# A change to a kernel

A Trainium2 kernel in raw Bass. Each change is traced through the code before it is run; then its result is given, and at the end why.

## The inputs

The reference program's inputs, by name, type and shape:

~~~text
x: float32 [6250, 256]
src: int32 [206250]
dst: int32 [206250]
edge_weight1: float32 [206250, 1]
L0_gnn_Wq: float32 [256, 256]
L0_gnn_bq: float32 [256]
L0_gnn_Wk: float32 [256, 256]
L0_gnn_bk: float32 [256]
L0_gnn_Wv: float32 [256, 256]
L0_gnn_bv: float32 [256]
L0_gnn_Wo: float32 [256, 256]
L0_gnn_bo: float32 [256]
L0_mix_w_qkv: float32 [1536, 256]
L0_mix_w_out: float32 [256, 512]
L0_mix_b_out: float32 [256]
L0_ffn_gate_w: float32 [256, 8]
L0_ffn_gate_b: float32 [8]
L0_ffn_w1: float32 [8, 256, 1024]
L0_ffn_b1: float32 [8, 1024]
L0_ffn_w2: float32 [8, 1024, 256]
L0_ffn_b2: float32 [8, 256]
~~~

## The kernel

This version passes the check below. Parts that the changes do not touch are left out, as marked.

~~~python
import concourse.bass as bass
from concourse import mybir
from contextlib import ExitStack
N = 6250
NT = 49
NP = NT * 128
E = 206250
NB = 1612
NBP = 1664
EP = NBP * 128
D = 256
H = 8
C = 977
CP = 1024
CE = 978
J = 8
RING = 6
ROW = 520
BLK = 64
MB = 72
TW = 5
HR = 258
XW = 514
BATCHES = ((0, 2), (2, 4), (4, 5), (5, 6), (6, 7))
MIX = 16
AUX = 8
CH = 300
QI = 320
WIDE = 50 * QI + 4 * J * ROW
WAIT_ROWS = 21
PER_TILE = 3
PUMP = 2
EPS = 1e-5
BIG = 1e30
class Sem:
    def __init__(self, handle):
        self.h = handle
        self.n = 0
    def inc(self, ins, k=1):
        ins.then_inc(self.h, k)
        self.n += k
        return (self, self.n)
class Waits:
    def __init__(self):
        self.seen = {}
    def __call__(self, eng, *tokens):
        for tok in tokens:
            if tok is None:
                continue
            s, v = tok
            key = (id(eng), id(s))
            if self.seen.get(key, 0) < v:
                eng.wait_ge(s.h, v)
                self.seen[key] = v
def gps_layer_kernel(nc, x, src, dst, wall, ball, wmix, wqm, wout, wo, bo, b_out, gate_w, gate_b, w1, b1, w2, b2, out):
# ... lines 56 to 61 left out
    ALU = mybir.AluOpType
    ACT = mybir.ActivationFunctionType
    AX = mybir.AxisListType
    V, S, T, G, Y = nc.vector, nc.scalar, nc.tensor, nc.gpsimd, nc.sync
    ctx = ExitStack()
    with ctx:
        sems = {}
        def sem(name):
            sems[name] = Sem(ctx.enter_context(nc.semaphore(name)))
            return sems[name]
        A = ctx.enter_context(nc.sbuf_tensor("arena", [128, 53008 - WIDE], f32))
        with nc.sbuf_tensor("lead0", [128, 11776], f32) as _, nc.sbuf_tensor("row_halves", [128, 1024], f32r) as HX, \
                nc.sbuf_tensor("lead1", [128, 3200], f32) as _, nc.sbuf_tensor("front_halves", [128, 4352], f32r) as HF, \
                nc.sbuf_tensor("lead2", [128, 9792], f32) as _, nc.sbuf_tensor("rear_halves", [128, 2496], f32r) as HB:
            pass
        with nc.sbuf_tensor("halves", [128, WIDE], f32r) as HL:
            pass
        R12 = ctx.enter_context(nc.sbuf_tensor("wide", [128, WIDE], f32))
        top = [0]
        def take(n):
            top[0] += n
            assert top[0] <= 53008 - WIDE, top[0]
            return A[:, top[0] - n:top[0]]
        def r3(ap, b):
            return ap.rearrange("p (a b) -> p a b", b=b)
        def dram(name, shape, dt=f32):
            return nc.dram_tensor(name, shape, dt, kind="Internal").ap()
        ps = [ctx.enter_context(nc.psum_tensor(f"ps{i}", [128, 512], f32)) for i in range(8)]
# ... lines 90 to 99 left out
        def v(ins):
            return sv.inc(ins)
        def a(ins):
            return sa.inc(ins)
        def g(ins):
            return sg.inc(ins)
        def dma(eng, o, i, s, **kw):
            return s.inc(eng.dma_start(o, i, **kw), 16)
        def product(o, pairs, first=True, last=True):
            for i, (l, r) in enumerate(pairs):
                m = T.matmul(o, l, r, start=(first and i == 0), stop=(last and i == len(pairs) - 1))
            return m
        R0 = take(12544)
        R1 = R12[:, 0:50 * QI]
        R2 = R12[:, 50 * QI:WIDE]
        R3 = take(3848 + TW * (CH + 2) // 2)
        IDX = R12[:, WIDE - 3200:WIDE]
        xnT = R0.rearrange("p (t k n) -> p t k n", k=2, n=128)
# ... lines 118 to 123 left out
        M = r3(M_flat, 256)
# ... lines 125 to 151 left out
        def temp(n):
            pre[0] += n
            assert pre[0] <= 2048
            return R3[:, pre[0] - n:pre[0]]
# ... lines 156 to 192 left out
        def load_x(grp, q=Y):
            b = grp % 3
            if grp < 6:
                r = x[grp * 896:(grp + 1) * 896, :].rearrange("(t p) d -> p t d", p=128)
                return dma(q, xbuf[b], r, s_x[b])
            r = x[grp * 896:grp * 896 + 768, :].rearrange("(t p) d -> p t d", p=128)
            dma(q, xbuf[b][:, 0:6, :], r, s_x[b])
            return dma(q, xbuf[b][0:N - 48 * 128, 6, :], x[48 * 128:N, :], s_x[b])
        t_x = {0: load_x(0, S)}
        s_w = sem("s_w")
        W = r3(R2[:, 0:1536], 768)
# ... lines 204 to 244 left out
        def spread(xt, js):
            for i in js:
                last = v(V.bn_stats(st[:, 6 * i:6 * i + 6], xt[:, i, :]))
            wait(V, last)
            for i in js:
                v(V.bn_aggr(mv[:, 2 * i:2 * i + 2], st[:, 6 * i:6 * i + 6]))
        def inverse_root(o, i, eps=None):
            wait(S, a(S.activation(o, i, ACT.Ln, bias=epsc if eps is None else eps)))
            return a(S.activation(o, o, ACT.Exp, scale=-0.5))
        def root(n):
            wait(S, (sv, sv.n))
            return inverse_root(rs[:, 0:n], r3(mv, 2)[:, 0:n, 1])
        def center(xt, i, o=None):
            wait(V, (sv, sv.n))
            o = xt if o is None else o
            return v(V.tensor_scalar(out=o[:, i, :], in0=xt[:, i, :], scalar1=mv[:, 2 * i:2 * i + 1],
                                     scalar2=rs[:, i:i + 1], op0=ALU.subtract, op1=ALU.mult))
        def norm(xt, n, o=None):
            spread(xt, range(n))
            wait(V, root(n))
            for i in range(n):
                last = center(xt, i, o)
            return last
# ... lines 268 to 324 left out
        QUARTERS = [(0, 13), (13, 26), (26, 39), (39, 50)]
        more = [None]
        t_kv = []
        def pump(n=1):
            for _ in range(n):
                if more[0] is not None and next(more[0], "end") == "end":
                    more[0] = None
        def take_rows(t_blk):
            wait(G, t_blk, t_ed)
            for c in range(50):
                s_row.inc(G.indirect_dma_start(out=rows[:, c, :], out_offset=None, in_=dst_d,
                                               in_offset=bass.IndirectOffsetOnAxis(ap=blki[:, c:c + 1], axis=0)), 16)
                if c % PER_TILE == PER_TILE - 1:
                    yield
        def take_own(t_rp):
            wait(G, t_rp, t_src)
            for c in range(NT):
                t_own = s_ix.inc(G.indirect_dma_start(out=own[c // 32][:, c % 32, :], out_offset=None, in_=src_d,
                                                      in_offset=bass.IndirectOffsetOnAxis(ap=rpc[:, c:c + 1], axis=1)), 16)
                if c % PER_TILE == PER_TILE - 1:
                    yield
            wait(Y, t_own)
            ids_of = q_d.rearrange("(p c) d -> p c d", c=NT)
            dma(Y, ids_of[:, 0:32, 256:QI], own[0].bitcast(f32), s_own)
            t_own_.append(dma(Y, ids_of[:, 32:NT, 256:QI], own[1].bitcast(f32), s_own))
        fetching = [None]
        def fetch_some(*behind):
            if fetching[0] is not None:
                wait(G, *behind)
                if next(fetching[0], "end") == "end":
                    fetching[0] = None
# ... lines 356 to 449 left out
            def spread_values(q):
                c0, c1 = QUARTERS[q]
                c1 = min(c1, NT)
                n = c1 - c0
                wait(V, (sv, sv.n))
                t = v(V.tensor_tensor(high[:, 0:n, :], iota[:, 0:NT].unsqueeze(1).to_broadcast([128, n, NT]),
                                      part_f[:, c0:c1].unsqueeze(2).to_broadcast([128, n, NT]), ALU.is_equal))
                wait(V, t, found.get(q - 2))
                spread_to[q] = v(V.tensor_tensor(spreadv[q % 2][:, 0:n, :, :], high[:, 0:n, :].unsqueeze(2).to_broadcast([128, n, 3, NT]),
                                                 vals[:, c0:c1, :].unsqueeze(3).to_broadcast([128, n, 3, NT]), ALU.mult))
                yield
            def place(q):
                c0, c1 = QUARTERS[q]
                c1 = min(c1, NT)
                wait(T, spread_to[q])
                for c in range(c0, c1):
                    m = T.matmul(sorted_[:, 0:3 * NT], low[:, c, :], spreadv[q % 2][:, c - c0, :, :].rearrange("p c n -> p (c n)"),
                                 start=(c == 0), stop=(c == NT - 1))
                    if c - c0 == (c1 - c0) // 2:
                        sp.inc(m)
                        yield
                found[q] = sp.inc(m)
# ... lines 472 to 487 left out
        rpc = temp(50).bitcast(i32)
        ind = temp(CH)
        nth = R3[:, 32:32 + CH]
        nrow, last_, few = R3[0:1, 2560:2560 + CH], R3[0:1, 2976:2976 + CH + 4], R3[0:1, 3400:3400 + NT]
        spot = R3[0:1, 2048:2048 + CH]
        tabC = R3[0:1, 3848:3848 + TW * (CH + 2) // 2].bitcast(i16).rearrange("p (c w) -> p c w", w=TW)
        tabF = R3[0:1, 3848:3848 + TW * (CH + 2) // 2].bitcast(u16)
        t_rg = [None]
        def tables(t_tb, digit):
# ... lines 497 to 511 left out
            for c in range(NT):
                (s_q0 if c < RING else s_q).inc(G.indirect_dma_start(out=qi[:, c, :], out_offset=None, in_=q_d,
                                                                     in_offset=bass.IndirectOffsetOnAxis(ap=permS[:, c:c + 1], axis=0)), 16)
            yield
            wait(T, t_ds)
# ... lines 517 to 539 left out
            for i in range(1, 3):
                n_ = min(128, CH - 128 * i)
                t_i = v(V.tensor_scalar(out=nth[:, 128 * i:128 * i + n_], in0=iota[:, 0:n_], scalar1=128.0 * i, scalar2=None, op0=ALU.add))
            t_z_ = v(V.memset(nsl, 0))
            yield
# ... lines 545 to 562 left out
            for i in range(3):
                made_.append(sp.inc(T.matmul(ps[5 + i][0:1, 0:CH], cf[:, i:i + 1], ind[0:50, :], start=True, stop=True)))
            v(V.tensor_scalar(out=mtmp[0:1, 0:NT], in0=mtmp[0:1, 0:NT], scalar1=0.0, scalar2=None, op0=ALU.max))
            wait(V, (sv, sv.n))
# ... lines 567 to 570 left out
            wait(V, made_[0])
            t = v(V.scalar_tensor_tensor(out=nrow, in0=nth[0:1, :], scalar=-8.0, in1=ps[5][0:1, 0:CH], op0=ALU.mult, op1=ALU.add))
            wait(T, t)
            made_.append(sp.inc(T.matmul(ps[5][0:1, 0:CH], cf[:, 3:4], ind[0:50, :], start=True, stop=True)))
            wait(V, t, made_[1])
            v(V.memset(last_[:, 0:4], 0.0))
            v(V.tensor_scalar(out=nrow, in0=nrow, scalar1=0.0, scalar2=8.0, op0=ALU.max, op1=ALU.min))
            t = v(V.scalar_tensor_tensor(out=spot, in0=nth[0:1, :], scalar=8.0, in1=ps[6][0:1, 0:CH], op0=ALU.mult, op1=ALU.add))
            wait(V, t)
            v(V.memset(nrow[:, 0:RING], float(J)))
            t = v(V.tensor_scalar(out=spot, in0=spot, scalar1=float((NT + 1) * BLK - J), scalar2=None, op0=ALU.min))
            yield
            wait(V, t, made_[2])
            v(V.tensor_scalar(out=tabC[:, 1:CH + 1, 1], in0=spot, scalar1=float(MB) / BLK, scalar2=None, op0=ALU.mult))
            v(V.tensor_scalar(out=tabC[:, 0:CH - 1, 3], in0=ps[7][0:1, 1:CH], scalar1=float(QI // BLK), scalar2=None, op0=ALU.mult))
            t = v(V.tensor_scalar(out=spot, in0=spot, scalar1=256.0, scalar2=None, op0=ALU.add))
            wait(V, t, made_[3])
            v(V.scalar_tensor_tensor(out=tabC[:, 0:CH - RING, 4], in0=ps[7][0:1, RING:CH], scalar=float(QI // BLK - 1),
                                     in1=spot[:, RING:CH], op0=ALU.mult, op1=ALU.add))
            t_f6 = v(V.scalar_tensor_tensor(out=mtmp[0:1, 58:58 + RING], in0=ps[7][0:1, 0:RING], scalar=float(QI // BLK - 1),
                                            in1=spot[:, 0:RING], op0=ALU.mult, op1=ALU.add))
            t = v(V.tensor_tensor(last_[:, 4:CH + 4], nth[0:1, :], ps[5][0:1, 0:CH], ALU.is_equal))
            wait(V, t, t_f6)
            v(V.tensor_copy(nsl[0:1, 52:52 + RING], mtmp[0:1, 58:58 + RING]))
            yield
            v(V.tensor_copy(tabC[:, 1:CH + 1, 2], last_[:, 0:CH]))
            v(V.tensor_copy(rowsT[0:1, 1:CH + 1], nrow))
            t = v(V.tensor_scalar(out=nrow, in0=nrow, scalar1=16.0, scalar2=None, op0=ALU.mult))
            wait(V, t)
            for i in range(RING):
                b_ = nrow.rearrange("p (n k) -> p k n", k=RING)[:, i, :]
                v(V.tensor_tensor_scan(tabC[:, 0:CH, 0].rearrange("p (n k) -> p k n", k=RING)[:, i, :], b_, b_, 0.0, ALU.add, ALU.bypass))
            yield
            wait(V, (sv, sv.n))
# ... lines 605 to 645 left out
        def mix_mean():
            wait(V, t_w2)
            t = v(V.tensor_reduce(mean, wmx.rearrange("p k (g d) -> p (k g) d", d=64), AX.X, ALU.add))
            wait(V, t)
            return v(V.tensor_scalar(out=mean, in0=mean, scalar1=1.0 / 64, scalar2=None, op0=ALU.mult))
        def center_s(xt, i, t_nm):
            wait(S, t_nm)
            return a(S.activation(xt[:, i, :], xt[:, i, :], ACT.Identity, bias=nmr[:, i:i + 1], scale=rs[:, i:i + 1]))
# ... lines 654 to 685 left out
                    pump()
                if t > 0:
                    tiles = [t - 1]
                else:
                    tiles = []
                if t == NT - 1:
                    tiles.append(t)
                for u in tiles:
                    b0, b1_ = ps[2 * (u % 2)], ps[2 * (u % 2) + 1]
                    wait(T, t_lo[u], t_bias.get(u - 2), t_W)
                    for b_, c0, n in ((b0, 0, 512), (b1_, 512, 256)):
                        m = product(b_[:, 0:n], [(xq[u % 2][:, i, k * 128:(k + 1) * 128], w[:, k, c0:c0 + n]) for k in range(2)
                                                 for i, w in ((0, wh), (0, wl), (1, wh))])
                    t_mm[u] = tm = sp.inc(m)
                    fetch_some(tm)
                    wait(V, tm, t_st[u % 3])
                    v(V.tensor_tensor(stage[u % 3][:, 0:256], b0[:, 0:256], bal[:, 0:256], ALU.add))
                    v(V.tensor_tensor(stv[u % 3][:, :, 0:32], r3(b0[:, 256:512], 32), r3(bal[:, 256:512], 32), ALU.add))
                    t_bias[u] = v(V.tensor_tensor(stage[u % 3][:, 520:776], b1_[:, 0:256], bal[:, 512:768], ALU.add))
                    wait(Y, t_bias[u])
                    dma(Y, kv_d[u * 128:(u + 1) * 128, :], stage[u % 3][:, 0:ROW], s_st[u % 3])
                    t_st[u % 3] = dma(Y, q_d[u * 128:(u + 1) * 128, 0:256], stage[u % 3][:, ROW:ROW + 256], s_st[u % 3])
                    if 16 <= u < 32:
                        i = u - 16
                        wait(Y, t_em)
                        t_hz = dma(Y, hb_d[i * 512:(i + 1) * 512, :].rearrange("(p j) d -> p (j d)", p=128), empty, s_hz)
                    if u == 0:
                        more[0] = ranks()
                    if u == 42:
                        t_wm = mix_mean()
                    pump()
            if grp + 3 < 7:
                if grp + 3 == 6:
                    wait(V, t_tp[grp * 7 + 6])
                    wait(Y, v(V.memset(xbuf[0][:, 6, :], 0.0)))
                wait(Y, t_tp[grp * 7 + 6])
                t_x[grp + 3] = load_x(grp + 3)
            wait(Y, t_xT[grp * 7 + 6])
            dma(Y, xn_d[grp * 896:(grp + 1) * 896, :].rearrange("(t p) d -> p t d", p=128), r3(R0[:, grp * 1792:(grp + 1) * 1792], 256), s_xn)
        while fetching[0] is not None:
            fetch_some()
        t_kv += t_st
        while more[0] is not None:
            pump()
        wait(V, (s_xn, s_xn.n), t_wm)
        V.memset(st[:, 16:17], 64 * EPS)
        t_wm = v(V.tensor_tensor(W0.rearrange("p k (g d) -> p (k g) d", d=64), wmx.rearrange("p k (g d) -> p (k g) d", d=64),
                                 mean.unsqueeze(2).to_broadcast([128, 32, 64]), ALU.subtract))
        e_fr = sem("e_fr").h
        def grant(n, *tokens):
            wait(T, *tokens)
            for _ in range(n):
                T.nop().then_inc(e_fr, 1)
        grant(RING - 1, t_bias[NT - 1], *t_st, (s_xn, s_xn.n), t_wm)
        kvb = [b.rearrange("p (j n) -> p j n", n=ROW) for b in
               [z[:, i * J * ROW:(i + 1) * J * ROW] for z, i in ((R2, 0), (R0, 0), (R0, 1), (R2, 2), (R2, 3), (R2, 1))]]
        kvv = [b[:, :, 256:ROW].rearrange("p j (h e) -> p j h e", e=33) for b in kvb]
        prod = R3[:, 0:2048]
        slow, kvs, q_row, o_row = prod[:, 0:256], prod[:, 256:256 + ROW], prod[:, 776:776 + QI], prod[:, 1096:1352]
        sp_ = R0[:, 12416:12512]
        mo = [R0[:, 11392:11648], *means]
        aT = r3(R0[:, 11648:11904], 128)
        acc3 = acc.rearrange("p (h e) -> p h e", e=33)
        psE = [ps[0], ps[1], ps[5]]
        xm = [R0[:, 8320 + 512 * i:8576 + 512 * i] for i in range(RING)]
        xr = [R0[:, 8576 + 512 * i:8832 + 512 * i] for i in range(RING)]
        brow = R0[0:1, 11904:12416]
        xw_ = [r3(b, 128) for b in (R0[:, 10368:10624], R0[:, 10624:10880], R1[:, NT * QI:NT * QI + 256])]
        raw = R0[:, 10880:11392]
        wq_s, wou_s = r3(R0[:, 8320:9344], 256), r3(R0[:, 9344:10368], 256)
        T1 = R0[:, 10368:11392]
        dsb = R0[:, 11904:12416]
        kv_sb = [M_flat, dsb]
        k_ps, v_ps = ps[4][:, 0:256], ps[4][:, 256:512]
        ssq, rr_, eps64 = st[:, 0:8], st[:, 8:16], st[:, 16:17]
        xm3 = [r3(b, 128) for b in xm]
        S_ps = S_sb
        S3 = S_ps.rearrange("p (j h) -> p j h", h=8)
        p_ps = ps[3][:, 0:8 * J]
        p3 = p_ps.rearrange("p (j h) -> p j h", h=8)
        D3 = Db.rearrange("p (j h) -> p j h", h=8)
        q_ps = ps[2][:, 0:256]
        qsf = R1
        ixf = R1.bitcast(i32)
        mkf = R3[:, 2048:2048 + (NT + 1) * MB // 2].bitcast(bf16)
        base_ps = [ps[4][:, 0:256], ps[7][:, 0:256]]
        def esem(n):
            return sem("e_" + n).h
        e_arr = [esem(f"arr{i}") for i in range(RING)]
        e_d, e_e, e_pv, e_sc, e_al, e_dm = [esem(n) for n in ("d", "e", "pv", "sc", "al", "dm")]
        e_prod, e_red, e_mask, e_max, e_n0, e_n1, e_n2, e_n3 = [esem(n) for n in
            ("prod", "red", "mask", "max", "n0", "n1", "n2", "n3")]
        e_fin, e_tp, e_at, e_wo, e_ao = [esem(n) for n in ("fin", "tp", "at", "wo", "ao")]
        e_x, e_bs = [[esem(f"{n}{i}") for i in range(RING)] for n in ("x", "bs")]
        e_xs, e_ix, e_i0, e_go, e_q = [esem(n) for n in ("xs", "ix", "i0", "go", "q")]
        e_bp, e_bc, e_br = [esem(n) for n in ("bp", "bc", "br")]
        e_kv, e_ke, e_k1, e_k2, e_k3, e_ks, e_kz, e_dz, e_wm = [esem(n) for n in
            ("kv", "ke", "k1", "k2", "k3", "ks", "kz", "dz", "wm")]
        e_xw = [esem(f"xw{i}") for i in range(3)]
        s_ag = sem("s_ag")
        e_so, e_si, e_sa, e_sd, e_se, e_sl, e_sg, e_s1 = [esem(n) for n in ("so", "si", "sa", "sd", "se", "sl", "sg", "s1")]
        l_fin, l_tp, l_at, l_wo, l_ao, l_sc = [esem(n) for n in ("lfin", "ltp", "lat", "lwo", "lao", "lsc")]
        loop = ExitStack()
        block = loop.enter_context(nc.Block())
        def regs(e, pre, names, init):
            out_ = []
            for n, i in zip(names, init):
                r = e.alloc_register(pre + n)
                e.reg_mov(r, i)
                out_.append(r)
            return out_
        def val(e, r, hi=1 << 24):
            return e.snap(r, min_val=0, max_val=hi)
        UNITS = 2 * NT
        def aligned(e, kind, end, hint=False):
            return nc.Fori(0, end, engines=(kind,))
        def rounds(e, pre, body, step, between, aux=AUX, kind=None):
            def turns(end, hint=False):
                return aligned(e, kind, end, hint) if kind is not None else e.Fori(0, end)
            (cnt_,) = regs(e, pre, ["cnt"], [1])
            e.reg_load(cnt_, nsl[0:1, 62:63])
            e.reg_add(cnt_, cnt_, -(MIX + 2 + AUX))
            with turns(MIX, True):
                for k in range(RING):
                    body(k, mix=True, i=k)
            for i in range(2 * RING):
                body(i % RING, join=step, i=i)
            between[0]()
            with turns(aux):
                for k in range(RING):
                    body(k, aux=True)
            between[1]()
            with turns(val(e, cnt_)):
                for k in range(RING):
                    body(k)
        def late_tiles(e, ns, tl, tile):
            e.reg_mov(tl, 0)
            e.reg_load(ns, nsl[0:1, 0:1])
            with e.While(lambda: val(e, ns) > 0):
                e.reg_add(ns, ns, BLK)
                tile()
                e.reg_add(tl, tl, 1)
                e.reg_load(ns, nsl[0:1, bass.ds(val(e, tl, NT), 1)])
        def late_rows(e, ns, row_):
            with e.While(lambda: val(e, ns) > 0):
                row_()
                e.reg_add(ns, ns, -1)
        @block.sync
        def _(e):
            p, u, bs, last = regs(e, "y_", ["p", "u", "bs", "last"], [0, 0, 0, 0])
            def tile_in(k):
                e.dma_start(xm[k], xn_d[bass.ds(val(e, u, 47 * 128), 128), :]).then_inc(e_x[k], 16)
                e.dma_start(xr[k], x[bass.ds(val(e, u, 47 * 128), 128), :]).then_inc(e_x[k], 16)
                e.reg_add(u, u, 128)
            e.wait_ge(sv.h, t_rg[0][1])
            e.wait_ge(s_q0.h, s_q0.n)
            for k in range(RING):
                e.reg_load(p, nsl[0:1, 52 + k:53 + k])
                e.dma_start(ixb[k], ixf[:, bass.ds(val(e, p, NT * QI + 320 - J), J)]).then_inc(e_i0, 16)
            e.reg_mov(bs, 0)
            e.wait_ge(e_i0, 16 * RING)
            for k in range(RING):
                e.nop().then_inc(e_ix, 1)
            e.wait_ge(sv.h, t_wm[1])
            e.wait_ge(s_xn.h, s_xn.n)
            used, w = regs(e, "y_", ["used", "w"], [2, 0])
            def mix_in(i):
                e.dma_start(xw_[i], xn_d[bass.ds(val(e, w, 47 * 128), 128), :].rearrange("p (k n) -> p k n", n=128)).then_inc(e_xw[i], 16)
                e.reg_add(w, w, 128)
            for i in range(3):
                mix_in(i)
            with aligned(e, mybir.EngineType.SP, NT // 3 - 1):
                for i in range(3):
                    e.wait_ge(e_kv, used)
                    e.reg_add(used, used, 2)
                    mix_in(i)
            e.wait_ge(e_kv, UNITS - 6)
            e.dma_start(xw_[0], xn_d[48 * 128:NP, :].rearrange("p (k n) -> p k n", n=128)).then_inc(e_xw[0], 16)
            e.wait_ge(e_kv, UNITS)
            e.dma_start(wq_s, kpart(wqm)).then_inc(e_wm, 16)
            e.dma_start(wou_s, kpart(wout)).then_inc(e_wm, 16)
            e.wait_ge(e_kv, UNITS + 3)
            e.dma_start(xm[RING - 1], xn_d[48 * 128:NP, :]).then_inc(e_xs, 16)
            e.dma_start(xr[RING - 1][0:N - 48 * 128, :], x[48 * 128:N, :]).then_inc(e_xs, 16)
            e.dma_start(xr[RING - 1][N - 48 * 128:128, :], x[0:NP - N, :]).then_inc(e_xs, 16)
            e.dma_start(brow[:, 0:256], row(bo)).then_inc(e_br, 16)
            e.dma_start(brow[:, 256:512], row(b_out)).then_inc(e_br, 16)
            for k in range(RING - 1):
                tile_in(k)
            e.wait_ge(e_bs[RING - 1], 16)
            tile_in(RING - 1)
            with aligned(e, mybir.EngineType.SP, AUX - 1):
                e.reg_add(bs, bs, 16)
                for k in range(RING):
                    if k == RING - 1:
                        e.reg_add(last, bs, 16)
                    e.wait_ge(e_bs[k], last if k == RING - 1 else bs)
                    tile_in(k)
        @block.gpsimd
        def _(e):
            g_, freed, n_, ns, tl, ld, so, w2 = regs(
                e, "g_", ["g", "freed", "n", "ns", "tl", "ld", "so", "w2"], [0, 1, 0, 0, 0, 0, 0, 0])
            e.wait_ge(sv.h, t_rg[0][1])
            e.wait_ge(e_ix, RING)
            e.nop().then_inc(e_go, 1)
            def body(k):
                e.reg_add(g_, g_, 1)
                e.reg_add(freed, freed, 1)
                e.load([n_], rowsT[0:1, bass.ds(val(e, g_, CH - 14), 1)])
                e.wait_ge(e_fr, freed)
                e.nop().then_inc(e_dm, 1)
                e.wait_ge(e_ix, g_)
                e.nop().then_inc(e_dm, 1)
                def fetch(j):
                    e.indirect_dma_start(out=kvb[k][:, j, :], out_offset=None, in_=kv_d,
                                         in_offset=bass.IndirectOffsetOnAxis(ap=ixb[k][:, j:j + 1], axis=0)).then_inc(e_arr[k], 16)
                with e.If_eq(n_, J):
                    for j in range(J):
                        fetch(j)
                with e.Else():
                    for j in range(J):
                        with e.If_cmp(n_, j, "IS_GT"):
                            fetch(j)
            def late_row():
                e.reg_add(so, so, 1)
                e.reg_add(w2, w2, 16)
                e.wait_ge(e_so, so)
                e.nop().then_inc(e_dm, 1)
                e.indirect_dma_start(out=ixs, out_offset=None, in_=src_d, in_offset=bass.IndirectOffsetOnAxis(ap=offi, axis=1)
                                     ).then_inc(e_si, 16)
                e.wait_ge(e_si, w2)
                e.nop().then_inc(e_dm, 1)
                e.indirect_dma_start(out=kvs, out_offset=None, in_=kv_d, in_offset=bass.IndirectOffsetOnAxis(ap=ixs, axis=0)
                                     ).then_inc(e_sa, 16)
            def late_tile():
                e.reg_add(so, so, 1)
                e.reg_add(ld, ld, 1)
                e.wait_ge(e_so, so)
                e.nop().then_inc(e_dm, 1)
                e.indirect_dma_start(out=q_row, out_offset=None, in_=q_d, in_offset=bass.IndirectOffsetOnAxis(ap=permc, axis=0)
                                     ).then_inc(e_sg, 16)
                late_rows(e, ns, late_row)
                e.wait_ge(s_ag.h, 16 * NT)
                e.nop().then_inc(e_dm, 1)
                e.wait_ge(l_ao, ld)
                e.nop().then_inc(e_dm, 1)
                e.indirect_dma_start(out=at_d, out_offset=bass.IndirectOffsetOnAxis(ap=permc, axis=0), in_=o_row, in_offset=None
                                     ).then_inc(l_sc, 16)
            (cnt_,) = regs(e, "g_", ["cnt"], [1])
            e.reg_load(cnt_, nsl[0:1, 62:63])
            with aligned(e, mybir.EngineType.Pool, val(e, cnt_), hint=True):
                for k in range(RING):
                    body(k)
            for c in range(NT):
                e.wait_ge(e_ao, c + 2)
                e.indirect_dma_start(out=at_d, out_offset=bass.IndirectOffsetOnAxis(ap=permS[:, c:c + 1], axis=0),
                                     in_=qs[:, c, :], in_offset=None).then_inc(s_ag.h, 16)
            late_tiles(e, ns, tl, late_tile)
        @block.scalar
        def _(e):
            g_, gn, ns, tl, ld, sd, f_, qa, ix_, o_at, tp, u, bc, bd = regs(
                e, "a_", ["g", "gn", "ns", "tl", "ld", "sd", "f", "qa", "ix", "o_at", "tp", "u", "bc", "bd"],
                [0, 1, 0, 0, 0, 0, 0, 0, 0, 0, 0, 0, 0, 1])
            e.nop().then_inc(e_ao, 1)
            e.nop().then_inc(e_bc, 1)
            e.nop().then_inc(e_ks, 1)
            e.wait_ge(e_go, 1)
            e.wait_ge(sv.h, t_wm[1])
            e.wait_ge(s_q.h, s_q.n)
            e.wait_ge(s_q0.h, s_q0.n)
            e.activation(q_ps, qsf[:, 0:256], ACT.Copy).then_inc(e_q, 1)
            e.wait_ge(e_n0, 1)
            def tile_end():
                with e.If_eq(f_, 1):
                    e.reg_add(tp, tp, 1)
                    e.wait_ge(e_tp, tp)
                    e.activation(aT, r3(ps[6][:, 0:256], 128), ACT.Copy).then_inc(e_at, 1)
                    e.wait_ge(e_wo, tp)
                    e.activation(qsf[:, bass.ds(val(e, o_at, NT * QI), 256)], ps[6][:, 256:512], ACT.Copy).then_inc(e_ao, 1)
                    e.reg_add(o_at, o_at, QI)
            def base_out(k):
                e.reg_add(bc, bc, 1)
                e.reg_add(bd, bd, 1)
                e.wait_ge(e_bp, bc)
                e.activation(xm[k], base_ps[k % 2], ACT.Copy).then_inc(e_bc, 1)
                e.wait_ge(e_bc, bd)
                e.dma_start(base_d[bass.ds(val(e, u, 48 * 128), 128), :], xm[k]).then_inc(e_bs[k], 16)
                e.reg_add(u, u, 128)
            def take_raw():
                e.wait_ge(e_ks, g_)
                e.wait_ge(e_kv, g_)
                e.activation(raw, ps[4][:, :], ACT.Copy).then_inc(e_ke, 1)
            def normalise(o):
                e.wait_ge(e_ke, g_)
                for h in range(8):
                    m = e.activation(o[:, 64 * h:64 * h + 64], raw[:, 64 * h:64 * h + 64], ACT.Square, accum_out=ssq[:, h:h + 1])
                m.then_inc(e_k1, 1)
                e.wait_ge(e_k1, g_)
                e.activation(rr_, ssq, ACT.Ln, bias=eps64).then_inc(e_k2, 1)
                e.wait_ge(e_k2, g_)
                e.activation(rr_, rr_, ACT.Exp, scale=-0.5).then_inc(e_k3, 1)
                e.wait_ge(e_k3, g_)
                for h in range(8):
                    m = e.activation(o[:, 64 * h:64 * h + 64], raw[:, 64 * h:64 * h + 64], ACT.Copy, scale=rr_[:, h:h + 1])
                m.then_inc(e_ks, 1)
            def join(i):
                if i < 2:
                    take_raw()
                if i == 3:
                    e.wait_ge(e_kv, UNITS + 1)
                    e.activation(dsb, finite, ACT.Copy, scale=0.0).then_inc(e_kz, 1)
                    e.wait_ge(e_kz, 1)
                    for h in range(4):
                        for q in range(2):
                            at = slice(128 * h + 64 * q, 128 * h + 64 * q + 64)
                            m = e.activation(dsb[64 * q:64 * q + 64, at], ps[7][64 * q:64 * q + 64, at], ACT.Copy)
                    m.then_inc(e_ke, 1)
                if i == 5:
                    e.wait_ge(e_ks, UNITS + 1)
                    e.wait_ge(e_kv, UNITS + 2)
                    e.activation(T1[:, 0:512], ps[4][:, :], ACT.Copy)
                    e.activation(T1[:, 512:1024], ps[7][:, :], ACT.Copy).then_inc(e_ke, 1)
                if i == 7:
                    e.wait_ge(e_kv, UNITS + 3)
                    e.activation(M_flat, ps[4][:, :], ACT.Copy, scale=64.0 / N).then_inc(e_ke, 1)
            def record():
                e.reg_add(g_, g_, 1)
                e.reg_add(gn, gn, 1)
                e.load([f_, qa, ix_], tabF[:, bass.ds(val(e, g_, CH - 14) * TW + 2, 3)])
            def query():
                return e.activation(q_ps, qsf[:, bass.ds(val(e, qa, NT * QI), 256)], ACT.Copy)
            def indices(k):
                e.activation(ixb[k], ixf[:, bass.ds(val(e, ix_, NT * QI + 320 - J), J)], ACT.Copy).then_inc(e_ix, 1)
            e.load([f_, qa, ix_], tabF[:, 2:5])
            e.wait_ge(e_prod, 1)
            query().then_inc(e_e, 1)
            indices(0)
            def body(k, mix=False, join=None, aux=False, i=0):
                record()
                e.wait_ge(e_prod, gn)
                query()
                e.activation(p_ps, Db[:, 0:8 * J], ACT.Exp)
                e.activation(alpha[k], D3[:, J, :], ACT.Exp).then_inc(e_e, 1)
                indices((k + 1) % RING)
                if mix:
                    take_raw()
                if join is not None:
                    join(i)
                if mix or (join is not None and i < 2):
                    normalise(kv_sb[i % 2])
                tile_end()
                if aux:
                    base_out((k - 2) % RING)
            def first_out():
                for k in range(RING):
                    body(k, aux=k > 0)
            def last_out():
                base_out(RING - 2)
                base_out(RING - 1)
            rounds(e, "a_", body, join, (first_out, last_out), AUX - 1, mybir.EngineType.Activation)
            for _ in range(2):
                record()
                tile_end()
            def late_row():
                e.reg_add(sd, sd, 1)
                e.wait_ge(e_sd, sd)
                e.activation(sp_[:, 32:48], sp_[:, 16:32], ACT.Exp).then_inc(e_se, 1)
            def late_tile():
                e.reg_add(ld, ld, 1)
                late_rows(e, ns, late_row)
                e.wait_ge(l_tp, ld)
                e.activation(aT, r3(ps[6][:, 0:256], 128), ACT.Copy).then_inc(l_at, 1)
                e.wait_ge(l_wo, ld)
                e.activation(o_row, ps[6][:, 256:512], ACT.Copy).then_inc(l_ao, 1)
            late_tiles(e, ns, tl, late_tile)
        @block.tensor
        def _(e):
            cg, f_, tp, bp, xw, mw, ns, tl, ld = regs(
                e, "t_", ["g", "f", "tp", "bp", "xw", "mw", "ns", "tl", "ld"], [0, 0, 0, 0, 0, 16, 0, 0, 0])
            e.wait_ge(sv.h, sv.n)
            for i in (1, 2, 0):
                m = e.matmul(psE[i][:, :], ident, finite, start=True, stop=True)
            m.then_inc(e_fr, 1)
            def base_of(k):
                o = base_ps[k % 2]
                e.matmul(o, ident, xr[k], start=True, stop=False)
                for i in range(2):
                    e.matmul(o, xm3[k][:, i, :], M[:, i, :], start=False, stop=False)
                e.matmul(o, ones[0:1, :], brow[:, 0:256], start=False, stop=False)
                e.matmul(o, ones[0:1, :], brow[:, 256:512], start=False, stop=True).then_inc(e_bp, 1)
            def keys_values(slot, half):
                for o, c in ((k_ps, 256 * half), (v_ps, 512 + 256 * half)):
                    for i in range(2):
                        m = e.matmul(o, xw_[slot][:, i, :], W0[:, i, c:c + 256], start=(i == 0), stop=(i == 1))
                m.then_inc(e_kv, 1)
            def dots(half, last=False):
                for i in range(2):
                    c = 256 * half + 128 * i
                    m = e.matmul(ps[7][:, c:c + 128], kv_sb[half][:, 128 * i:128 * i + 128], kv_sb[half][:, 256 + 128 * i:384 + 128 * i],
                                 start=False, stop=(last and i == 1))
                return m
            e.wait_ge(e_dz, 1)
            e.matmul(ps[7][:, :], ident, dsb, start=True, stop=False)
            e.wait_ge(e_xw[0], 16)
            keys_values(0, 0)
            def mix_step(i):
                e.wait_ge(e_ks, cg)
                dots((i + 1) % 2)
                t = (i + 1) // 2
                if i % 2 == 1:
                    e.wait_ge(e_xw[t % 3], mw)
                e.wait_ge(e_ke, cg)
                keys_values(t % 3, (i + 1) % 2)
            def join(i):
                if i < 3:
                    e.wait_ge(e_ks, UNITS - 1 + i)
                    m = dots((i + 1) % 2, i == 2)
                if i == 0:
                    e.wait_ge(e_ke, UNITS - 1)
                    keys_values(0, 1)
                if i == 2:
                    m.then_inc(e_kv, 1)
                if i == 4:
                    e.wait_ge(e_ke, UNITS + 1)
# ... lines 1110 to 1121 left out
            def first_base():
                e.wait_ge(e_ke, UNITS + 3)
                e.wait_ge(e_br, 32)
                e.wait_ge(e_xs, 48)
                base_of(RING - 1)
            def turn(k):
                e.reg_add(tp, tp, 1)
                e.wait_ge(e_fin, tp)
                e.nop().then_inc(e_dm, 1)
                e.wait_ge(e_ao, tp)
                e.transpose(ps[6][:, 0:128], mo[k % 3][:, 0:128], ident)
                e.transpose(ps[6][:, 128:256], mo[k % 3][:, 128:256], ident).then_inc(e_tp, 1)
            def project():
                e.wait_ge(e_at, tp)
                e.matmul(ps[6][:, 256:512], aT[:, 0, :], wo_s[:, 0, :], start=True, stop=False)
                e.matmul(ps[6][:, 256:512], aT[:, 1, :], wo_s[:, 1, :], start=False, stop=True).then_inc(e_wo, 1)
            def record():
                e.reg_add(cg, cg, 1)
                e.load([f_], tabF[:, bass.ds(val(e, cg, CH - 14) * TW + 2, 1)])
            def body(k, mix=False, join=None, aux=False, i=0):
                b = (k - 1) % RING
                record()
                if mix and i == RING - 1:
                    e.reg_add(mw, mw, 16)
                if aux:
                    e.reg_add(bp, bp, 1)
                    if k == 0:
                        e.reg_add(xw, xw, 32)
                with e.If_eq(f_, 1):
                    turn(k)
                e.wait_ge(e_pv, cg)
                for j in range(0, J, 2):
                    m = e.matmul(psE[(k + 1) % 3][:, :], ident, kvv[b][:, j:j + 2, :, 0:32], start=(j == 0), stop=(j == J - 2))
                m.then_inc(e_fr, 1)
                if mix:
                    mix_step(i)
                if join is not None:
                    join(i)
                with e.If_eq(f_, 1):
                    project()
                if aux:
                    e.wait_ge(e_x[k], xw)
                    e.wait_ge(e_bc, bp)
                    base_of(k)
# ... lines 1166 to 1171 left out
            def late_tile():
                e.reg_add(ld, ld, 1)
                e.wait_ge(e_ao, NT + 1)
                e.nop().then_inc(e_dm, 1)
                e.wait_ge(l_fin, ld)
                e.transpose(ps[6][:, 0:128], mo[0][:, 0:128], ident)
                e.transpose(ps[6][:, 128:256], mo[0][:, 128:256], ident).then_inc(l_tp, 1)
                e.wait_ge(l_at, ld)
                e.matmul(ps[6][:, 256:512], aT[:, 0, :], wo_s[:, 0, :], start=True, stop=False)
                e.matmul(ps[6][:, 256:512], aT[:, 1, :], wo_s[:, 1, :], start=False, stop=True).then_inc(l_wo, 1)
            late_tiles(e, ns, tl, late_tile)
        @block.vector
        def _(e):
            cg, cn, c6, arr, p, f_, tf, ns, tl, ld, so, sa_, sg_, sl, se = regs(
                e, "v_", ["g", "cn", "c6", "arr", "p", "f", "tf", "ns", "tl", "ld", "so", "sa", "sg", "sl", "se"],
                [0, 1, RING - 3, 16 * J, 0, 0, 0, 0, 0, 0, 0, 0, 0, 0, 0])
            e.wait_ge(sv.h, sv.n)
# ... lines 1189 to 1203 left out
            def link(ins):
                e.reg_add(sl, sl, 1)
                ins.then_inc(e_sl, 1)
                e.wait_ge(e_sl, sl)
            def divide(out_, done):
                e.tensor_scalar(out=rin, in0=acc3[:, :, 32], scalar1=1e-30, scalar2=None, op0=ALU.max).then_inc(e_n2, 1)
                e.wait_ge(e_n2, tf)
                e.reciprocal(rin, rin).then_inc(e_n3, 1)
                e.wait_ge(e_n3, tf)
                e.tensor_tensor(out_.rearrange("p (h d) -> p h d", d=32), acc3[:, :, 0:32],
                                rin.unsqueeze(2).to_broadcast([128, 8, 32]), ALU.mult).then_inc(done, 1)
            def scores(k, count, arrived):
                e.wait_ge(e_arr[k], arrived)
                e.tensor_tensor(prod.rearrange("p (j n) -> p j n", n=256), kvb[k][:, :, 0:256],
                                q_ps.unsqueeze(1).to_broadcast([128, J, 256]), ALU.mult).then_inc(e_prod, 1)
                e.wait_ge(e_prod, count)
                e.tensor_reduce(S_ps[:, 0:8 * J], prod.rearrange("p (n d) -> p n d", d=32), AX.X, ALU.add).then_inc(e_red, 1)
            scores(0, 1, 16 * J)
            def record(k):
                e.reg_add(cg, cg, 1)
                e.reg_add(c6, c6, 1)
                e.load([arr, p, f_], tabF[:, bass.ds(val(e, cg, CH - 14) * TW, 3)])
            def total(k):
                e.wait_ge(e_fr, c6)
                two = psE[(k + 1) % 3].rearrange("p (i h d) -> p i h d", i=2, d=32)
                e.tensor_tensor(acc3[:, :, 32], acc3[:, :, 32], weight[k % 3], ALU.add)
                e.tensor_tensor(acc3[:, :, 0:32], acc3[:, :, 0:32], two[:, 0], ALU.add).then_inc(e_s1, 1)
                e.wait_ge(e_s1, cg)
                e.tensor_tensor(acc3[:, :, 0:32], acc3[:, :, 0:32], two[:, 1], ALU.add).then_inc(e_sc, 1)
            def tile_end(k):
                with e.If_eq(f_, 1):
                    e.reg_add(tf, tf, 1)
                    e.wait_ge(e_sc, cg)
                    divide(mo[k % 3], e_fin)
            def fade(k):
                e.wait_ge(e_sc, cg)
                e.tensor_tensor(acc3, acc3, alpha[(k + 3) % RING].unsqueeze(2).to_broadcast([128, 8, 33]), ALU.mult).then_inc(e_al, 1)
            def body(k):
                b = (k - 1) % RING
                record(k)
                e.reg_add(cn, cn, 1)
                m_now = mkf[:, bass.ds(val(e, p, (NT + 1) * MB - J - 1), J + 1)]
                total(k)
                tile_end(k)
                e.wait_ge(e_e, cg)
                e.tensor_tensor(kvv[b][:, :, :, 0:32], kvv[b][:, :, :, 0:32], p3.unsqueeze(3).to_broadcast([128, J, 8, 32]), ALU.mult
                                ).then_inc(e_pv, 1)
                e.tensor_reduce(weight[k % 3], p_ps.rearrange("p (j h) -> p h j", h=8), AX.X, ALU.add)
                e.wait_ge(e_red, cg)
                e.tensor_tensor(S3[:, 0:J + 1, :], S3[:, 0:J + 1, :], m_now.unsqueeze(2).to_broadcast([128, J + 1, 8]), ALU.add
                                ).then_inc(e_mask, 1)
                e.wait_ge(e_mask, cg)
                e.tensor_reduce(peak, S_ps.rearrange("p (j h) -> p h j", h=8), AX.X, ALU.max).then_inc(e_max, 1)
                e.wait_ge(e_max, cg)
                e.tensor_tensor(D3, S3[:, 0:J + 1, :], peak.unsqueeze(1).to_broadcast([128, J + 1, 8]), ALU.subtract).then_inc(e_d, 1)
                e.wait_ge(e_d, cg)
                e.tensor_copy(S3[:, J, :], peak)
                fade(k)
                scores((k + 1) % RING, cn, arr)
            (cnt_,) = regs(e, "v_", ["cnt"], [1])
            e.reg_load(cnt_, nsl[0:1, 62:63])
            with aligned(e, mybir.EngineType.DVE, val(e, cnt_), hint=False):
                for k in range(RING):
                    body(k)
            for k in range(2):
# ... lines 1269 to 1273 left out
                e.wait_ge(e_al, cg)
                e.nop().then_inc(e_dm, 1)
            def late_row():
                e.reg_add(so, so, 1)
                e.reg_add(se, se, 1)
                e.reg_add(sa_, sa_, 16)
                e.tensor_scalar(out=sp_[:, 64:65], in0=sp_[:, 65:66], scalar1=0.0, scalar2=-BIG, op0=ALU.is_le, op1=ALU.mult)
                link(e.tensor_copy(offi, offf))
                e.nop().then_inc(e_so, 1)
                e.wait_ge(e_sa, sa_)
                link(e.tensor_tensor(slow, kvs[:, 0:256], q_row[:, 0:256], ALU.mult))
                link(e.tensor_reduce(sp_[:, 0:8], slow.rearrange("p (h d) -> p h d", d=32), AX.X, ALU.add))
                link(e.tensor_scalar(out=sp_[:, 0:8], in0=sp_[:, 0:8], scalar1=sp_[:, 64:65], scalar2=None, op0=ALU.add))
                link(e.tensor_tensor(sp_[:, 8:16], sp_[:, 0:8], peak, ALU.max))
                e.tensor_tensor(sp_[:, 16:24], sp_[:, 0:8], sp_[:, 8:16], ALU.subtract)
                link(e.tensor_tensor(sp_[:, 24:32], peak, sp_[:, 8:16], ALU.subtract))
                e.tensor_copy(peak, sp_[:, 8:16]).then_inc(e_sd, 1)
                e.wait_ge(e_se, se)
                link(e.tensor_tensor(acc3, acc3, sp_[:, 40:48].unsqueeze(2).to_broadcast([128, 8, 33]), ALU.mult))
                link(e.tensor_tensor(slow.rearrange("p (h d) -> p h d", d=32),
                                     kvs[:, 256:ROW].rearrange("p (h e) -> p h e", e=33)[:, :, 0:32],
                                     sp_[:, 32:40].unsqueeze(2).to_broadcast([128, 8, 32]), ALU.mult))
                e.tensor_tensor(acc3[:, :, 0:32], acc3[:, :, 0:32], slow.rearrange("p (h d) -> p h d", d=32), ALU.add)
                e.tensor_tensor(acc3[:, :, 32], acc3[:, :, 32], sp_[:, 32:40], ALU.add)
                e.tensor_scalar(out=offf, in0=offf, scalar1=1.0, scalar2=float(E), op0=ALU.add, op1=ALU.min)
                link(e.tensor_scalar(out=sp_[:, 65:66], in0=sp_[:, 65:66], scalar1=-1.0, scalar2=None, op0=ALU.add))
                e.nop().then_inc(e_dm, 1)
            def late_tile():
                e.reg_add(ld, ld, 1)
                e.reg_add(tf, tf, 1)
                e.reg_add(sg_, sg_, 16)
                e.reg_add(so, so, 1)
                e.wait_ge(e_tp, NT)
                e.tensor_copy(permc, permS[:, bass.ds(val(e, tl, NT), 1)])
                e.tensor_copy(offf, rpS[:, bass.ds(val(e, tl, NT), 1)])
                e.tensor_copy(sp_[:, 65:66], degS[:, bass.ds(val(e, tl, NT), 1)])
                e.memset(peak, -0.1 * BIG)
                link(e.memset(acc, 0.0))
                e.nop().then_inc(e_so, 1)
                e.wait_ge(e_sg, sg_)
                e.nop().then_inc(e_dm, 1)
                late_rows(e, ns, late_row)
                divide(mo[0], l_fin)
                e.wait_ge(l_sc, sg_)
                e.nop().then_inc(e_dm, 1)
            late_tiles(e, ns, tl, late_tile)
            e.nop().then_inc(sv.h, 1)
        sv.n += 2
        loop.close()
# ... lines 1323 to 1325 left out
        XH = R12[:, 0:NT * XW].rearrange("p (t w) -> p t w", w=XW)
# ... lines 1327 to 1338 left out
        for grp in range(7):
            n_ = 7 if grp < 6 else 6
            c0, r0 = grp * 7, grp * 896
            rows_of = lambda d, r: d[r:r + 128 * n_, :].rearrange("(t p) d -> p t d", p=128)
            dma(Y, XH[:, c0:c0 + 7, 0:256], at_d[r0:r0 + 896, :].rearrange("(t p) d -> p t d", p=128), s_x2[grp])
            t_x2[grp] = dma(Y, XH[:, c0:c0 + n_, 256:512], rows_of(base_d, r0 + 128), s_x2[grp])
        t_x2[6] = dma(Y, XH[:, 48, 256:512], base_d[0:128, :], s_x2[6])
        wait(V, t_fin)
# ... lines 1347 to 1356 left out
        def seq(ins):
            wait(V, v(ins))
        gate_ps = [ps[7], ps[2]]
        def turn_h(u):
            pt = ps[4 + u % 3]
            wait(T, t_h[u], t_hT.get(u - 3))
            for k in range(2):
                m = T.transpose(pt[:, k * 128:(k + 1) * 128], XH[:, u, 256 + k * 128:256 + (k + 1) * 128], ident)
            t_ = sp.inc(m)
            wait(S, t_, t_lg.get(u - 3))
            t_hT[u] = a(S.activation(hT[u % 3], r3(pt[:, 0:256], 128), ACT.Copy))
        def gate(u):
            wait(T, t_hT[u], t_ld.get(u // 7 - 2))
            for k in range(2):
                m = T.matmul(gate_ps[u // 7 % 2][:, u % 7 * 8:u % 7 * 8 + 8], hT[u % 3][:, k, :], gw[:, k, :], start=(k == 0), stop=(k == 1))
            t_lg[u] = sp.inc(m)
        def logits(grp):
            wait(V, t_lg[grp * 7 + 6])
            t_ld[grp] = v(V.tensor_tensor(e3(L)[:, grp * 7:grp * 7 + 7, :], e3(gate_ps[grp % 2][:, 0:56]),
                                          gbias.unsqueeze(1).to_broadcast([128, 7, 8]), ALU.add))
        def route(g0, g1):
# ... lines 1378 to 1432 left out
            for c in range(c0, c1):
                t_sc[0] = s_sc.inc(G.indirect_dma_start(out=hb_d, out_offset=bass.IndirectOffsetOnAxis(ap=slotS[:, c:c + 1], axis=0),
                                                  in_=XH[:, c, 256:XW], in_offset=None, bounds_check=H * CP - 1, oob_is_err=False), 16)
        t_sc = [None]
        routes = []
        def advance():
            if routes and next(routes[0], "end") == "end":
                routes.pop(0)
# ... lines 1441 to 1456 left out
        def root2(grp, t_):
            wait(S, t_)
            return inverse_root(rss[grp % 2], r3(mvs[grp % 2], 2)[:, :, 1])
        def scale2(grp, t_):
            r = rss[grp % 2]
            wait(V, t_)
            return v(V.scalar_tensor_tensor(out=nms[grp % 2], in0=r3(mvs[grp % 2], 2)[:, :, 0], scalar=-1.0, in1=r, op0=ALU.mult, op1=ALU.mult))
        def out_group(grp):
            wait(Y, t_sum[grp])
            if grp < 6:
                return dma(Y, out[grp * 896:(grp + 1) * 896, :].rearrange("(t p) d -> p t d", p=128), XH[:, grp * 7:grp * 7 + 7, 0:256], s_o)
            dma(Y, out[grp * 896:grp * 896 + 768, :].rearrange("(t p) d -> p t d", p=128), XH[:, 42:48, 0:256], s_o)
            return dma(Y, out[48 * 128:N, :], XH[0:N - 48 * 128, 48, 0:256], s_o)
        def center_h(u):
            i, b = u % 7, u // 7 % 2
            t_h[u] = a(S.activation(XH[:, u, 256:512], XH[:, u, 0:256], ACT.Identity, bias=nms[b][:, i:i + 1], scale=rss[b][:, i:i + 1]))
# ... lines 1473 to 1489 left out
        def load_w(e, i):
            wait(Y, t_ws[i].get(e - 1))
            t_wl[i][e] = dma(Y, (w1r, w2r)[i], kpart((w1, w2)[i][e]), s_we[i])
        def split(eng, inc, hi, lo, x):
            wait(eng, inc(eng.tensor_copy(hi, x)))
            return inc(eng.tensor_tensor(lo, x, hi.bitcast(f32), ALU.subtract))
        def split_w(e, i):
            w, hi, lo = [z[:, o:o + 2048] for z, o in ((R0, 2048 * i), (HL, (25344, 20480)[i]), (HL, (27392, 22528)[i]))]
            wait(G, t_wl[i][e], (t_l1, t_l2)[i].get(e - 1))
            for c in range(0, 2048, 256):
                t = g(G.tensor_copy(hi[:, c:c + 256], w[:, c:c + 256]))
            wait(G, t)
            for c in range(0, 2048, 256):
                t_ws[i][e] = g(G.tensor_tensor(lo[:, c:c + 256], w[:, c:c + 256], hi[:, c:c + 256].bitcast(f32), ALU.subtract))
# ... lines 1504 to 1541 left out
        def load_r(e):
            wait(Y, t_sc, t_o, t_xp.get(e - 2), *t_y.get(e - 2, ()))
            r = hb_d[e * CP:(e + 1) * CP, :].rearrange("(j p) d -> p j d", p=128)
            first = dma(Y, rowb[e % 2][0], r[:, 0:4, :], s_rf[e % 2])
            return first, dma(Y, rowb[e % 2][1], r[:, 4:8, :], s_re[e % 2])
# ... lines 1547 to 1550 left out
        def turn(e, jj):
            wait(T, t_rl[e][jj])
            for k in range(2):
                b = ps[k]
                wait(T, bank_free.get(k))
                for j in range(4):
                    m = T.transpose(b[:, j * 128:(j + 1) * 128], rowb[e % 2][jj][:, j, k * 128:(k + 1) * 128], ident)
                t_xp[e] = sp.inc(m)
                wait(V, t_xp[e], t_l1.get(e - 1))
                bank_free[k] = split(V, v, *[z[:, k, jj * 512:(jj + 1) * 512] for z in (xh, xl)], b[:, :])
            t_xc[e] = bank_free[1]
        COLS = [(0, 490), (490, 488)]
# ... lines 1563 to 1573 left out
        for e in range(8):
# ... lines 1575 to 1598 left out
            for j in range(0, 8, 2):
# ... lines 1600 to 1629 left out
                for jj in (j, j + 1):
                    t_yq[q] = s_ye[q % 4].inc(G.indirect_dma_start(
                        out=out, out_offset=bass.IndirectOffsetOnAxis(ap=rows_[:, jj % 4, 256:257].bitcast(i32), axis=0),
                        in_=y[:, (jj - j) * 256:(jj - j + 1) * 256], in_offset=None, bounds_check=N - 1, oob_is_err=False,
                        compute_op=ALU.add), 16)
# ... lines 1635 to 1637 left out
def kernel(x, src, dst, edge_weight1, L0_gnn_Wq, L0_gnn_bq, L0_gnn_Wk, L0_gnn_bk, L0_gnn_Wv, L0_gnn_bv, L0_gnn_Wo,
# ... lines 1639 to 1645 left out
    arrays = {
# ... lines 1647 to 1651 left out
        "w1": n(L0_ffn_w1), "b1": n(L0_ffn_b1).reshape(8, 8, 128).transpose(2, 0, 1).reshape(128, 64),
        "w2": n(L0_ffn_w2), "b2": n(L0_ffn_b2),
    }
    nc = bacc.Bacc("TRN2", target_bir_lowering=False, num_devices=1)
    args, feed = [], {}
    for name, arr in arrays.items():
        arr = np.ascontiguousarray(arr)
        feed["in_" + name] = arr
        args.append(nc.dram_tensor("in_" + name, arr.shape, mybir.dt.from_np(arr.dtype), kind="ExternalInput").ap())
    out = nc.dram_tensor("out_0", (N, D), mybir.dt.float32, kind="ExternalOutput").ap()
# ... lines 1662 to 1665 left out
~~~

## The check

Each version is built for the chip and then run in the instruction-level simulator with its race detector on. The run must end, and the outputs must be finite and agree with the reference within bounds. A version can fail by a data race, a semaphore race, a deadlock, NaN or inf, wrong values, a read of memory that it has not written, or a refusal by the build. The simulator fills memory that was never written with NaN and refuses most reads of bytes that still belong to an earlier tile. The race detector takes semaphore waits and drains, with what follows from them, as order. Queue order serves between TensorE's matmuls and transposes, except in the row-tile case below; on another engine it does not order a compute instruction's write after an earlier compute instruction's read, whatever the distance. It also counts as data races, when nothing orders them, two engines on one PSUM bank and 32-partition quadrant, reads included; two matmuls from different row tiles of one tiling mode into one bank and quadrant; and two Pool instructions in which different Q7 cores both read or both write the same 16 partitions, the cores being counted from each operand's start partition. A wait on an engine's compute instruction covers its earlier compute instructions. Most reads of SBUF or PSUM bytes last written under another tensor's name are refused, padding included.

## Change 1, to the kernel above

~~~diff
--- before.py
+++ after.py
@@ -883,8 +883,8 @@
                     tile_in(k)
         @block.gpsimd
         def _(e):
-            g_, freed, n_, ns, tl, ld, so, w2 = regs(
-                e, "g_", ["g", "freed", "n", "ns", "tl", "ld", "so", "w2"], [0, 1, 0, 0, 0, 0, 0, 0])
+            g_, freed, n_, ar_, ns, tl, ld, so, w2 = regs(
+                e, "g_", ["g", "freed", "n", "ar", "ns", "tl", "ld", "so", "w2"], [0, 1, 0, 0, 0, 0, 0, 0, 0])
             e.wait_ge(sv.h, t_rg[0][1])
             e.wait_ge(e_ix, RING)
             e.nop().then_inc(e_go, 1)
@@ -892,6 +892,8 @@
                 e.reg_add(g_, g_, 1)
                 e.reg_add(freed, freed, 1)
                 e.load([n_], rowsT[0:1, bass.ds(val(e, g_, CH - 14), 1)])
+                if k == RING - 1:
+                    e.load([ar_], tabF[:, bass.ds(val(e, g_, CH - 14) * TW, 1)])
                 e.wait_ge(e_fr, freed)
                 e.nop().then_inc(e_dm, 1)
                 e.wait_ge(e_ix, g_)
@@ -906,6 +908,9 @@
                     for j in range(J):
                         with e.If_cmp(n_, j, "IS_GT"):
                             fetch(j)
+                if k == RING - 1:
+                    e.wait_ge(e_arr[k], ar_)
+                    e.nop().then_inc(e_dm, 1)
             def late_row():
                 e.reg_add(so, so, 1)
                 e.reg_add(w2, w2, 16)
~~~

### Trace

1. Hunk 1 adds a Pool register `ar_`, with names and initial values both extended to nine. Hunk 2, only for `k == RING - 1`, loads `ar_` from `tabF` at word `g_ * TW`. Hunk 3, only for that `k`, adds `e.wait_ge(e_arr[k], ar_)` and a nop that increments `e_dm`. Touched: the `tabF` bytes (read), `e_arr[5]` (waited on), `e_dm`, one register.

2. Register list. The names are `g, freed, n, ar, ns, tl, ld, so, w2` and the values are `[0, 1, 0, 0, 0, 0, 0, 0, 0]`. Nine pairs with nine, so `freed` still starts at 1 and the rest at 0. Vector allocates fifteen in one such call, so a tenth on Pool with `cnt` is modest. Nothing shifts here.

3. Is the new table read ordered and in bounds? Before the loop Pool executes `e.wait_ge(sv.h, t_rg[0][1])`, the same token that guards `rowsT` and `nsl`. The assignment of `t_rg[0]` is in a left-out line. The printed lines write column 0 of `tabC` by the scans, after `rowsT` is written from `nrow`, and then `wait(V, (sv, sv.n))` follows. `tabF` is a view of the same R3 words as `tabC`, so the name matches. The index is bounded by `CH - 14` = 286, inside 301 entries. Inside the block, later accesses of these words, besides Pool's own, are reads by Scalar, Tensor and Vector. No fault shows in the access itself.

4. What does column 0 of entry c mean? `nrow` holds rows per block with block numbers from 0. It is multiplied by 16, and for each i in 0..5 the scan over `tabC[:, 0:CH, 0]` viewed `"p (n k) -> p k n"` makes a running sum along blocks i, i+6, i+12. So entry c is the arrival total of slot c % 6 through block c. Unlike columns 1 and 2, which are stored at `1:CH + 1`, column 0 is not shifted.

5. Vector confirms it. `scores(0, 1, 16 * J)` covers block 0. Body k=0 makes `cg` 1, loads `arr` from entry 1, and calls `scores(1, cn, arr)`, which waits on `e_arr[1]`. Entry 1 belongs to slot 1, as step 4 says.

6. Which block is Pool on when it reads? `g_` starts at 0 and `reg_add(g_, g_, 1)` comes first. At k=0 `g_` is 1, and `rowsT[1]` is `nrow[0]`, since `rowsT[0:1, 1:CH + 1]` is copied from `nrow`. So Pool with `g_` = g fetches block g-1. At k=5 of trip 0, `g_` is 6 and block 5 goes into slot 5.

7. Does the loaded entry match slot 5? The load takes entry 6, whose column 0 is slot 0's sum: 16 × (nrow[0] + nrow[6]). `V.memset(nrow[:, 0:RING], float(J))` makes nrow[0] to nrow[5] equal to 8. The value is 128 + 16·nrow[6], while entry 5 would have been 128.

8. What can `e_arr[5]` reach by then? Its printed increments come only from `fetch` with k=5, each 16. In trip 0 there are eight fetches, so it stops at 128. The next increment belongs to block 11, issued by Pool after this wait. If nrow[6] is at least 1, the wait asks for at least 144 and can never be met.

9. Is nrow[6] positive? It is clamped to 0..8 from the tile's remaining rows; the inputs to that sum are partly left out (`tables`). A real block carries at least one row, and 206250 edges over 6250 nodes give about 33 per node, several blocks for each of 49 tiles, so block 6 is no padding. Should it be empty, trip n still demands n+2 blocks of slot 0 against n+1 blocks in slot 5; with mostly full blocks the shortage comes back.

10. Does another engine release it? Vector at k=5 of trip 0 has `cg` 6 and waits on `e_arr[0]` for the same total, which needs block 6. Only Pool fetches block 6. Scalar then stalls on `e_prod` and Tensor on `e_pv`. Nothing outside Pool increments `e_arr[5]`, so the wait closes on itself.

11. The nop after the wait adds 1 to `e_dm`. No printed wait uses `e_dm`, so it is harmless.

12. Weighing: the access and register are sound, but the entry is one block ahead and belongs to another slot. Pool should block at the end of its first trip, with `e_arr[5]` at 128 and a larger target, on every schedule. The forecast is a hang, reached before any output is written.

Verdict before the run: it deadlocks (chance of passing: 3 in 100).

### Result

The version deadlocked.

~~~text
DeadlockException: Deadlock detected!
simulate(): machine quiescent with 23 timeline(s) still parked — deadlock:
  Core 0: PL waits for an instruction of its own.
  The program has branches, so an instruction said to be still to come may never run.
  Core 0: PL is stuck at I-3810 (EventSemaphore, just after kernel.py:902): e_arr5 (Sem129) is 128 and must be >= 256. PL I-3729 (DMACopy, kernel.py:902) adds 16 on each pass of its loop, and PL is stuck in that loop at I-3810; 15 more instructions would add to it.
  Core 0: SP is stuck at I-13716 (FusedRegOps, just before kernel.py:853): e_kv (Sem169) is 6 and must be >= 8. PE I-6326 (Matmult, kernel.py:1084) adds 1 on each pass of its loop, and PE is stuck in that loop at I-6537; 9 more instructions would add to it.
  Core 0: ACT is stuck at I-13779 (FusedRegOps, just before kernel.py:1021): e_prod (Sem136
~~~

## Trying a fix

Step 7 found it. The message's target of 256 on `e_arr5` is entry 6, slot 0's 16 × (8 + 8), while block 5 brings slot 5 to 128. A repair must load entry 5; reading before `g_` is advanced supplies it.

~~~diff
--- before.py
+++ after.py
@@ -890,9 +890,9 @@
             e.nop().then_inc(e_go, 1)
             def body(k):
+                if k == RING - 1:
+                    e.load([ar_], tabF[:, bass.ds(val(e, g_, CH - 14) * TW, 1)])
                 e.reg_add(g_, g_, 1)
                 e.reg_add(freed, freed, 1)
                 e.load([n_], rowsT[0:1, bass.ds(val(e, g_, CH - 14), 1)])
-                if k == RING - 1:
-                    e.load([ar_], tabF[:, bass.ds(val(e, g_, CH - 14) * TW, 1)])
                 e.wait_ge(e_fr, freed)
                 e.nop().then_inc(e_dm, 1)
~~~

At k=5 `g_` is now 6n + 5 in trip n, so the load takes slot 5's total through the block just fetched. All its increments are issued before the wait and the next ones after it, so neither a shortage nor an uncounted increment remains. Index 0 stays legal because nothing is subtracted. The remaining risk is a left-out line that alters column 0, but Vector relies on the same totals. A pass is likely. Chance of passing: 92 in 100.

The patched version passed the check.

The pass confirms that the moved load ends the deadlock without bringing a race in the checked run; the patched version was not run on a chip. The patch cures the fault and gives up no part of the change, since Pool still waits for slot 5 once a trip. "Index 0 stays legal" concerns only the declared minimum: with k = 5 this load's index starts at 5. Column 0 after the left-out lines stayed a named risk.

## Why change 1 failed

The deciding rule comes from the code and the message: a queue cannot pass a wait whose only remaining increments stand behind it. Before the change Pool had no wait on `e_arr` at all; Vector made those waits while Pool went on fetching. The Trainium skill's page on debugging hangs names unsatisfiable semaphore waits as a usual cause, so a chip would hang too (not run).

The trace in hindsight. Steps 7 and 8 decided it, with the right cause. The message settles step 9's doubt: the reported target means `nrow[6]` is 8; that step leaned on the partly left-out `tables`.

Step 3 is false in "inside 301 entries": `TW * (CH + 2) // 2` is 755 words, 1510 halves, so 302 entries.

Step 10 is false in "Tensor on `e_pv`". Vector at k = 5 increments `e_pv` to 6 before it calls `scores`, which meets Tensor's target of 6. Tensor most likely stops in `mix_step(5)` at `e.wait_ge(e_ke, cg)`, with 5 of 6, since Scalar's sixth `take_raw` follows its blocked `e_prod` wait. The reported `e_kv` of 6 fits: one opening call and five mix steps.

To carry over. When a wait takes its target from a table that other engines index with their own counters, work out which slot and block the entry describes, and compare it with the counter's value at the load, before or after its increment.
